# A change to a kernel

A Trainium2 kernel in raw Bass. Each change is traced through the code before it is run; then its result is given, and at the end why.

## The inputs

From the reference program:

~~~python
kernel_name = 'mk_xattn_ffn_d1_seqx_r4_563f42'
~~~

The reference program's inputs, by name, type and shape:

~~~text
x: float32 [8, 256, 256]
ctx_1024: float32 [8, 256, 256]
L0_xattn_igate_w: float32 [8, 768]
L0_xattn_igate_b: float32 [8]
L0_xattn_fgate_w: float32 [8, 768]
L0_xattn_fgate_b: float32 [8]
L0_xattn_ln_scale: float32 [256]
L0_ffn_Wr: float32 [256, 8]
L0_ffn_br: float32 [8]
L0_ffn_W1: float32 [8, 256, 1024]
L0_ffn_b1: float32 [8, 1024]
L0_ffn_W2: float32 [8, 1024, 256]
L0_ffn_b2: float32 [8, 256]
~~~

## The kernel

This version passes the check below. Parts that the changes do not touch are left out, as marked.

~~~python
from contextlib import ExitStack
import concourse.bass as bass
from concourse import mybir
ALU = mybir.AluOpType
ACT = mybir.ActivationFunctionType
AX_X = mybir.AxisListType.X
F32 = mybir.dt.float32
F32R = mybir.dt.float32r
BF16 = mybir.dt.bfloat16
U32 = mybir.dt.uint32
P = 128
MASKED = -1.0e30
DROPPED = 1.0e6
LN_EPS = 1e-5
NORM_EPS = 1e-6
class Link:
    def __init__(self, engine, sem):
        self.engine, self.sem, self.n = engine, sem, 0
    def __call__(self, instruction):
        instruction.then_inc(self.sem, 1)
        self.n += 1
        self.engine.wait_ge(self.sem, self.n)
def build_program(nc, x, ctx, igate_w, igate_b, fgate_w, fgate_b, ln_scale, Wr, br, W1, b1, W2, b2, out):
    NBATCH, S, D = x.shape
    NH = igate_w.shape[0]
    DH = D // NH
    E, _, HID = W1.shape
    N = NBATCH * S
    NT = N // P
    HALVES = S // P
    KC = D // P
    HPC = P // DH
    BH = NBATCH * NH
    CAP = N * 2 // E
    TT = CAP // P
    HJ = HID // P
    DV = DH + 1
    SCALE = float(DH) ** -0.5
    OW = P // 2
    VPAD = OW - DV + 1
    LDG = 4
    NG = NT // LDG
    ROW = D + 4
    TOKEN, FIRST, GATE = D, D + 1, D + 2
    WPIECE = 2 * HID // 4
    PIECES = 2 * KC * HID // WPIECE
    assert HALVES == 2 and KC == 2 and BH == 64 and PIECES == HJ == 8 and TT == 4
# ... lines 48 to 51 left out
    slots = nc.dram_tensor("slots", [E * CAP, ROW], F32).ap()
    parts = nc.dram_tensor("parts", [3, 2, BH, S], BF16).ap()
    both = ExitStack()
    with both:
        def sem(name):
            return both.enter_context(nc.semaphore(name))
        def sb(name, shape, dt, stack=both):
            return stack.enter_context(nc.sbuf_tensor(name, shape, dt))
        def psum(name, shape):
            return both.enter_context(nc.psum_tensor(name, shape, F32))
# ... lines 62 to 65 left out
        ps_x = psum("ps_x", [P, 1024])
        ps_t, ps_r = ps_x[:, 0:512], ps_x[:, 512:1024]
        ident = sb("ident", [P, P], F32)
# ... lines 69 to 72 left out
        first = ExitStack()
        x_all = sb("x_all", [P, NT, D], F32, first)
# ... lines 75 to 83 left out
        o_sb = sb("o_sb", [P, 2, NH * DV], F32, first)
        f_sb = sb("f_sb", [P, NH * DV], F32, first)
        h_sb = sb("h_sb", [P, 2, 2, D], F32, first)
        row = sb("row", [P, 4, 2, ROW], F32, first)
        rowT = sb("rowT", [P, KC, 2 * P], F32, first)
        pad_row = sb("pad_row", [P, ROW], F32, first)
        identb = sb("identb", [P, P], BF16, first)
        mask = sb("mask", [P, 4 * P], BF16, first)
        tri = sb("tri", [P, P], F32, first)
        stri = sb("stri", [P, P], BF16, first)
        ones = sb("ones", [P, P], F32, first)
        ones_b = sb("ones_b", [P, P], BF16, first)
# ... lines 96 to 101 left out
        br_b = sb("br_b", [P, E], F32, first)
        wr_sb = sb("wr_sb", [P, KC, E], F32, first)
# ... lines 104 to 117 left out
        mv_1 = sb("mv_1", [P, 2, 2], F32, first)
        rs_1 = sb("rs_1", [P, 2], F32, first)
        den = sb("den", [P, 2, NH], F32, first)
        iota_e = sb("iota_e", [P, E], F32, first)
        token_id = sb("token_id", [P, NT], U32, first)
        logits = sb("logits", [P, 2, E], F32, first)
        top = sb("top", [P, 2, 8], F32, first)
        topi = sb("topi", [P, 2, 8], U32, first)
        topf = sb("topf", [P, 2, 2], F32, first)
        hot = sb("hot", [P, 2, 2, E], F32, first)
        sel = sb("sel", [P, 2, E], BF16, first)
        before = sb("before", [P, NT + 1, E], BF16, first)
        gdiff = sb("gdiff", [P, 2], F32, first)
        gexp = sb("gexp", [P, 2], F32, first)
        hotrank = sb("hotrank", [P, 2, 2, E], F32, first)
        rank = sb("rank", [P, 2, 2], F32, first)
        over = sb("over", [P, 2, 2], F32, first)
        slot_f = sb("slot_f", [P, 2, 2], F32, first)
        slot_i = sb("slot_i", [P, 2, 4], U32, first)
        early = ExitStack()
# ... lines 138 to 142 left out
        am = sb("am", [BH, 2, S], F32, early)
        mrow = sb("mrow", [BH, S], F32, early)
        part = [sb(f"part{k}", [BH, 2, S], BF16, early) for k in range(3)]
        stat_x = sb("stat_x", [P, NT, 6], F32, early)
        gT = sb("gT", [2 * NH, LDG * P], F32, early)
        early.close()
        decay = sb("decay", [P, 2, NH * P], F32, first)
        cmat = sb("cmat", [P, 2, NH * P], F32, first)
# ... lines 151 to 165 left out
        dve_link, pool_link, act_link = sem("dve_link"), sem("pool_link"), sem("act_link")
# ... lines 167 to 169 left out
        consts = sem("consts")
# ... lines 171 to 183 left out
            sem("log_done"), sem("exp_done"), sem("q_ready"), sem("s_done"), sem("c_ready"), sem("o_done"))
        oT_done, oT_copied = sem("oT_done"), sem("oT_copied")
        state_done, state_ready, f_done, o_taken = sem("state_done"), sem("state_ready"), sem("f_done"), sem("o_taken")
        f_taken = sem("f_taken")
        h_stats, h_rstd, h_normed, x1_ready = sem("h_stats"), sem("h_rstd"), sem("h_normed"), sem("x1_ready")
        x1_out, x1_stats, x1_rstd, row_ready = sem("x1_out"), sem("x1_stats"), sem("x1_rstd"), sem("row_ready")
        row_turned, rowT_ready = sem("row_turned"), sem("rowT_ready")
        router_done, picked, gexp_ready, placed = sem("router_done"), sem("picked"), sem("gexp_ready"), sem("placed")
        rows_out = [sem("rows_out0"), sem("rows_out1")]
# ... lines 193 to 199 left out
        w_phase = sem("w_phase")
        acc_set, acc_in, acc_ready, res_out = sem("acc_set"), sem("acc_in"), sem("acc_ready"), sem("res_out")
        UNITS = NT
        STEPS = UNITS + 9
        NSMALL = 8
        def batch_at(step, lag):
            b = (step - lag) // 2
            return b if (step - lag) % 2 == 0 and 0 <= b < NBATCH else None
        def turn_bank(t):
            bank = (ps_s, ps_s, ps_a, ps_a)[t % 4]
            return bank[:, (t % 2) * 512:(t % 2 + 1) * 512]
        def out_bank(t):
            return (ps_a[:, 0:D], ps_a[:, 512:512 + D], ps_o[:, 0:D], ps_f[:, 0:D])[t]
        block = both.enter_context(nc.Block())
        @block.sync
        def _(sp):
            for g in range(NG):
                sp.dma_start(x_all[:, g * LDG:(g + 1) * LDG, :], x_t[:, g * LDG:(g + 1) * LDG, :]).then_inc(x_in[g], 16)
                sp.dma_start(c_all[:, g * LDG:(g + 1) * LDG, :], ctx_t[:, g * LDG:(g + 1) * LDG, :]).then_inc(c_in[g], 16)
            sp.wait_ge(pad_ready, 1)
            sp.dma_start(slots.rearrange("(t p) r -> p t r", p=P),
                         pad_row[:, :].rearrange("p (a r) -> p a r", a=1).broadcast_to([P, E * TT, ROW])).then_inc(pads_out, 16)
            def load_piece(e, j):
                if e >= 1:
                    sp.wait_ge(w_lo_ready, (e - 1) * PIECES + j + 1)
                if j < PIECES // 2:
                    k, half = j // 2, j % 2
                    src = W1[e, k * P:(k + 1) * P, half * WPIECE:(half + 1) * WPIECE]
                    sp.dma_start(w_raw[:, j, :], src).then_inc(w_in[j], 16)
                else:
                    c = 2 * (j - PIECES // 2)
                    src = W2[e, c * P:(c + 2) * P, :].rearrange("(a p) d -> p a d", p=P)
                    sp.dma_start(w_raw[:, j, :].rearrange("p (a d) -> p a d", a=2), src).then_inc(w_in[j], 16)
# ... lines 233 to 245 left out
            for b in range(NBATCH):
                sp.wait_ge(x1_ready, b + 1)
                sp.dma_start(out_t[:, 2 * b:2 * b + 2, :], x_all[:, 2 * b:2 * b + 2, :]).then_inc(x1_out, 16)
            def load_expert(e):
                if e >= 2:
                    sp.wait_ge(xg_turned, e - 1)
                    sp.wait_ge(weights_ready, e - 1)
                    sp.wait_ge(res_out, 16 * TT * (e - 1))
                sp.dma_start(xg[:, e % 2, :, :], slots[e * CAP:(e + 1) * CAP, :].rearrange("(t p) r -> p t r", p=P)
                             ).then_inc(xg_in[e % 2], 16)
                if e >= 2:
                    sp.wait_ge(acc_ready, TT * (e - 1))
                sp.dma_start(b2_b[:, e % 2, :], b2[e:e + 1, :].broadcast_to([P, D])).then_inc(b2_in[e % 2], 16)
            for s in range(2):
                sp.wait_ge(rows_out[s], 64 * NBATCH // 2)
            load_expert(0)
            load_expert(1)
# ... lines 263 to 268 left out
        def _(pool):
            link = Link(pool, pool_link)
            nc.gpsimd.memset(eps_half[:, :], -0.5)
            link(nc.gpsimd.memset(ident[:, :], 0.0))
            link(nc.gpsimd.affine_select(out=ident[:, :], in_=ident[:, :], compare_op=ALU.not_equal, fill=1.0,
                                         base=0, pattern=[[-1, P]], channel_multiplier=1))
            nc.gpsimd.memset(ones_b[:, :], 1.0)
            nc.gpsimd.memset(ones[:, :], 1.0).then_inc(consts, 1)
            def rstd_x(g):
                sl = slice(g * LDG, (g + 1) * LDG)
                pool.wait_ge(x_stats, g + 1)
                link(nc.gpsimd.tensor_scalar(rs_x[:, sl], mv_x[:, sl, 1], LN_EPS, None, ALU.add))
                nc.gpsimd.tensor_tensor(rs_x[:, sl], rs_x[:, sl], eps_half[:, 0:LDG], ALU.pow).then_inc(x_rstd, 1)
            rstd_x(0)
            nc.gpsimd.memset(tri[:, :], 1.0)
# ... lines 284 to 293 left out
                                    base=1 - P, pattern=[[0, P]], channel_multiplier=1)
            nc.gpsimd.affine_select(out=mask[:, :], in_=mask[:, :], compare_op=ALU.is_ge, fill=MASKED,
                                    base=0, pattern=[[0, 4], [1, P]], channel_multiplier=-1)
            nc.gpsimd.tensor_copy(identb[:, :], ident[:, :])
            nc.gpsimd.iota(pad_row[:, TOKEN:TOKEN + 1].bitcast(U32), pattern=[[0, 1]], base=int(DROPPED),
                           channel_multiplier=0).then_inc(pad_ready, 1)
            nc.gpsimd.iota(token_id[:, :], pattern=[[P, NT]], base=0, channel_multiplier=1)
            nc.gpsimd.iota(iota_e[:, :], pattern=[[1, E]], base=0, channel_multiplier=0,
                           allow_small_or_imprecise_dtypes=True)
            nc.gpsimd.memset(before[:, 0, :], 0.0).then_inc(consts, 1)
            rstd_x(2)
            nc.gpsimd.memset(rows_l[:, :], 1.0).then_inc(rows_set, 1)
            rstd_x(3)
            nc.gpsimd.memset(rows_r[:, :], 1.0).then_inc(rows_set, 1)
            nc.gpsimd.memset(state[:, :, :, :], 0.0)
            nc.gpsimd.memset(q_diag[:, :, :, :, :], 0.0).then_inc(consts, 1)
            link(nc.gpsimd.memset(v_aug[:, :, :], 1.0))
            for g in range(NG):
                pool.wait_ge(c_in[g], 16)
                for t in range(g * LDG, (g + 1) * LDG):
                    nc.gpsimd.tensor_copy(v_aug[:, t, 0:NH * DV].rearrange("p (h n) -> p h n", h=NH)[:, :, 0:DH], c_all[:, t, :].rearrange("p (h d) -> p h d", h=NH)
                                          ).then_inc(v_ready, 1)
            def decayed_keys(b):
                if b >= 2:
                    pool.wait_ge(state_done, b - 1)
                if b == 0:
                    pool.wait_ge(factors_ready, 1)
                nc.gpsimd.tensor_tensor(kdec[:, b % 2, :].rearrange("p (h d) -> p h d", h=NH),
                                        c_all[:, 2 * b, :].rearrange("p (h d) -> p h d", h=NH),
                                        kfac[:, b * NH:(b + 1) * NH].unsqueeze(2).broadcast_to([P, NH, DH]),
                                        ALU.mult).then_inc(kdec_ready, 1)
            decayed_keys(0)
            decayed_keys(1)
            for step in range(STEPS + 1):
                if (b := batch_at(step, -3)) is not None and b >= 2:
                    decayed_keys(b)
                if (b := batch_at(step, 2)) is not None:
                    pool.wait_ge(h_stats, b + 1)
                    link(nc.gpsimd.tensor_scalar(rs_h[:, :], mv_h[:, :, 1], LN_EPS, None, ALU.add))
                    nc.gpsimd.tensor_tensor(rs_h[:, :], rs_h[:, :], eps_half[:, 0:2], ALU.pow).then_inc(h_rstd, 1)
                if (b := batch_at(step, 3)) is not None:
                    hh = h_sb[:, b % 2, :, :]
                    pool.wait_ge(h_normed, b + 1)
                    link(nc.gpsimd.tensor_tensor(hh, hh, lns[:, :].unsqueeze(1).broadcast_to([P, 2, D]), ALU.mult))
                    x1 = x_all[:, 2 * b:2 * b + 2, :]
                    nc.gpsimd.tensor_tensor(x1, hh, x1, ALU.add).then_inc(x1_ready, 1)
                if (b := batch_at(step, 4)) is not None:
                    pool.wait_ge(x1_stats, b + 1)
                    link(nc.gpsimd.tensor_scalar(rs_1[:, :], mv_1[:, :, 1], LN_EPS, None, ALU.add))
                    nc.gpsimd.tensor_tensor(rs_1[:, :], rs_1[:, :], eps_half[:, 0:2], ALU.pow).then_inc(x1_rstd, 1)
                if (b := batch_at(step, 11)) is not None:
                    pool.wait_ge(placed, b + 1)
                    if b == 0:
                        pool.wait_ge(pads_out, 16)
                    for i in range(2):
                        for k in range(2):
                            c = 2 * i + k
                            nc.gpsimd.indirect_dma_start(
                                slots, bass.IndirectOffsetOnAxis(ap=slot_i[:, b % 2, c:c + 1], axis=0),
                                row[:, b % 4, i, :], None, bounds_check=E * CAP - 1, oob_is_err=False,
                            ).then_inc(rows_out[b % 2], 16)
            pool.wait_ge(w_phase, 1)
            nc.gpsimd.memset(acc[:, :, :], 0.0).then_inc(acc_set, 1)
            pool.wait_ge(acc_set, 1)
            pool.wait_ge(x1_out, 16 * NBATCH)
            for e in range(E):
                pool.wait_ge(xg_in[e % 2], 16 * (e // 2 + 1))
                pool.wait_ge(b2_in[e % 2], 16 * (e // 2 + 1))
                if e >= 1:
                    pool.wait_ge(res_out, 16 * TT * e)
                    pool.wait_ge(res_ready, TT * e)
                for t in range(TT):
                    nc.gpsimd.indirect_dma_start(
                        acc[:, t, :], None, out_rows,
                        bass.IndirectOffsetOnAxis(ap=xg[:, e % 2, t, TOKEN:TOKEN + 1].bitcast(U32), axis=0),
                        bounds_check=N - 1, oob_is_err=False).then_inc(acc_in, 16)
                pool.wait_ge(weights_ready, e + 1)
                for t in range(TT):
                    last = nc.gpsimd.tensor_scalar(bias_w[:, t, :], b2_b[:, e % 2, :], gate_w[:, e % 2, t:t + 1], None, ALU.mult)
                link(last)
                pool.wait_ge(acc_in, 16 * TT * (e + 1))
                for t in range(TT):
                    nc.gpsimd.tensor_tensor(acc[:, t, :], acc[:, t, :], bias_w[:, t, :], ALU.add).then_inc(acc_ready, 1)
                for t in range(TT):
                    pool.wait_ge(res_ready, TT * e + t + 1)
                    nc.gpsimd.indirect_dma_start(
                        out_rows, bass.IndirectOffsetOnAxis(ap=xg[:, e % 2, t, TOKEN:TOKEN + 1].bitcast(U32), axis=0),
                        res[:, t, :], None, bounds_check=N - 1, oob_is_err=False).then_inc(res_out, 16)
            pool.wait_ge(res_out, 16 * TT * E)
        @block.scalar
        def _(act):
            link = Link(act, act_link)
            act.dma_start(gw[0:NH, :], igate_w).then_inc(small_in, 16)
            act.dma_start(gw[NH:2 * NH, :], fgate_w).then_inc(small_in, 16)
            act.dma_start(gate_b[:, 0:NH], igate_b.rearrange("(a n) -> a n", a=1).broadcast_to([P, NH])).then_inc(small_in, 16)
            act.dma_start(gate_b[:, NH:2 * NH], fgate_b.rearrange("(a n) -> a n", a=1).broadcast_to([P, NH])).then_inc(small_in, 16)
            act.dma_start(b1_raw[:, :], b1.rearrange("e (j p) -> (e j) p", p=P)).then_inc(small_in, 16)
# ... lines 391 to 393 left out
            def gates_copy(g):
                act.wait_ge(gT_done, g + 1)
                if g >= 1:
                    act.wait_ge(gates_done, g)
                nc.scalar.activation(gT[:, :], ps_r[0:2 * NH, :], ACT.Copy).then_inc(gT_copied, 1)
# ... lines 399 to 414 left out
            def diag_queries(u):
                if u == 0:
                    act.wait_ge(consts, 3)
                if u >= 2:
                    act.wait_ge(s_done, u - 1)
                for j in range(HPC):
                    last = nc.scalar.activation(q_diag[DH * j:DH * (j + 1), u % 2, :, j, :],
                                                xcT[DH * j:DH * (j + 1), u, 0:KC, :], ACT.Copy)
                    last.then_inc(q_ready, 1)
            diag_queries(0)
            for step in range(STEPS + 1):
                if step < UNITS:
                    act.wait_ge(log_done, step + 1)
                    if step >= 2:
                        act.wait_ge(c_ready, step - 1)
                    nc.scalar.activation(decay[:, step % 2, :], ps_a[:, :], ACT.Exp).then_inc(exp_done, 1)
                if step + 1 < UNITS:
                    diag_queries(step + 1)
                if (b := batch_at(step, 7)) is not None:
                    act.wait_ge(row_turned, b + 1)
                    if b >= 1:
                        act.wait_ge(router_done, b)
                    nc.scalar.activation(rowT[:, :, :], ps_t.rearrange("p (k s) -> p k s", k=KC), ACT.Copy).then_inc(rowT_ready, 1)
                if 0 <= step - 1 < UNITS:
                    act.wait_ge(oT_done, step)
# ... lines 440 to 450 left out
                            ACT.Copy).then_inc(state_ready, 1)
                if (b := batch_at(step, 10)) is not None:
                    act.wait_ge(picked, b + 1)
                    nc.scalar.activation(gexp[:, :], gdiff[:, :], ACT.Exp).then_inc(gexp_ready, 1)
                if 0 <= (j := step - 4) < PIECES:
                    act.wait_ge(w_in[j], 16)
                    nc.scalar.activation(w_hi[0][:, j, :], w_raw[:, j, :], ACT.Copy).then_inc(w_hi_ready, 1)
            def x_high(e):
                act.wait_ge(xg_turned, e + 1)
                if e >= 2:
                    act.wait_ge(ffn1_done, HJ * (e - 1))
                nc.scalar.activation(x_hi[:, e % 2, :, :], ps_x[:, :].rearrange("p (k s) -> p k s", k=KC), ACT.Copy
                                     ).then_inc(x_hi_ready, 1)
# ... lines 464 to 483 left out
        def _(dve):
            link = Link(dve, dve_link)
            for g in range(NG):
# ... lines 487 to 495 left out
                for t in tiles:
                    if t >= LDG:
                        dve.wait_ge(xc_turned, t - LDG + 1)
                    nc.vector.tensor_scalar(xn[:, t % LDG, :], x_all[:, t, :], mv_x[:, t, 0:1], rs_x[:, t:t + 1],
                                            ALU.subtract, ALU.mult).then_inc(xn_ready, 1)
                if g == 0:
                    dve.wait_ge(gw_turned, 1)
                    w = 2 * NH
                    nc.vector.tensor_copy(gw_q[:, :, :], ps_t[:, 0:2 * w].rearrange("p (k n) -> p k n", k=KC))
                    nc.vector.tensor_copy(b1_cols[:, :], ps_t[:, 6 * w:6 * w + E * HJ])
                    link(nc.vector.tensor_copy(gw_v[:, :, :], ps_t[:, 4 * w:6 * w].rearrange("p (k n) -> p k n", k=KC)))
                    nc.vector.tensor_tensor(gw_c[:, :, :], ps_t[:, 2 * w:4 * w].rearrange("p (k n) -> p k n", k=KC),
                                            gw_v[:, :, :], ALU.add).then_inc(gw_ready, 1)
            dve.wait_ge(gates_done, NG)
            dve.wait_ge(small_in, 16 * NSMALL)
            link(nc.vector.tensor_tensor(gates[:, :, :], ps_f[:, 0:NT * 2 * NH].rearrange("p (t n) -> p t n", t=NT),
                                         gate_b[:, :].unsqueeze(1).broadcast_to([P, NT, 2 * NH]), ALU.add))
            nc.vector.scalar_tensor_tensor(out=fabs[:, :, :], in0=gates[:, :, NH:2 * NH], scalar=-1.0,
                                           in1=gates[:, :, NH:2 * NH], op0=ALU.mult, op1=ALU.max).then_inc(fabs_ready, 1)
            dve.wait_ge(softplus_ready, 1)
            nc.vector.scalar_tensor_tensor(out=logf[:, :, :], in0=gates[:, :, NH:2 * NH], scalar=0.0, in1=fabs[:, :, :],
                                           op0=ALU.min, op1=ALU.subtract).then_inc(logf_ready, 1)
            dve.wait_ge(csum_done, 1)
            for i in range(2):
# ... lines 520 to 527 left out
            dve.wait_ge(a_copied, 1)
            nc.vector.tensor_tensor_scan(mrow[:, :], am[:, 0, :], am[:, 0, :], -3.0e38, ALU.max, ALU.max).then_inc(m_scanned, 1)
            dve.wait_ge(m_scanned, 1)
            link(nc.vector.tensor_scalar(am[:, 1, :], mrow[:, :], -1.0, None, ALU.mult))
            for k in range(3):
                nc.vector.tensor_copy(part[k][:, :, :], am[:, :, :]).then_inc(parts_ready, 1)
                dve.wait_ge(parts_ready, k + 1)
                if k < 2:
# ... lines 536 to 543 left out
            for step in range(STEPS + 1):
# ... lines 545 to 607 left out
                    last.then_inc(x1_stats, 1)
                if (b := batch_at(step, 5)) is not None:
                    dve.wait_ge(x1_rstd, b + 1)
                    if b >= 4:
                        dve.wait_ge(rows_out[b % 2], 64 * (b // 2 - 1))
                    for i in range(2):
                        last = nc.vector.tensor_scalar(row[:, b % 4, i, 0:D], x_all[:, 2 * b + i, :], mv_1[:, i, 0:1],
                                                       rs_1[:, i:i + 1], ALU.subtract, ALU.mult)
                    last.then_inc(row_ready, 1)
                if (b := batch_at(step, 11)) is not None:
                    dve.wait_ge(router_done, min(b + 2, NBATCH + 1))
                    link(nc.vector.tensor_tensor(hotrank[:, :, :, :], hot[:, :, :, :],
                                                 ps_r[:, 64:64 + 2 * E].rearrange("p (i e) -> p i e", i=2).unsqueeze(2)
                                                 .broadcast_to([P, 2, 2, E]), ALU.mult))
                    link(nc.vector.tensor_reduce(rank[:, :, :], hotrank[:, :, :, :], AX_X, ALU.add))
                    nc.vector.tensor_scalar(over[:, :, :], rank[:, :, :], float(CAP), DROPPED, ALU.is_ge, ALU.mult)
                    link(nc.vector.scalar_tensor_tensor(out=slot_f[:, :, :], in0=topf[:, :, :], scalar=float(CAP),
                                                        in1=rank[:, :, :], op0=ALU.mult, op1=ALU.add))
                    if b >= 2:
                        dve.wait_ge(rows_out[b % 2], 64 * (b // 2))
                    nc.vector.tensor_tensor(slot_i[:, b % 2, :].rearrange("p (i k) -> p i k", i=2), slot_f[:, :, :],
                                            over[:, :, :], ALU.add)
                    dve.wait_ge(gexp_ready, b + 1)
                    rw = row[:, b % 4, :, :]
                    link(nc.vector.tensor_scalar(gdiff[:, :], gexp[:, :], 1.0, None, ALU.add))
                    link(nc.vector.reciprocal(rw[:, :, GATE], gdiff[:, :]))
                    nc.vector.tensor_tensor(rw[:, :, GATE + 1], gexp[:, :], rw[:, :, GATE], ALU.mult)
                    nc.vector.tensor_copy(rw[:, :, FIRST], topf[:, :, 0])
                    nc.vector.tensor_copy(rw[:, :, TOKEN].bitcast(U32), token_id[:, 2 * b:2 * b + 2]).then_inc(placed, 1)
                if (b := batch_at(step, 9)) is not None:
                    dve.wait_ge(router_done, b + 1)
                    if b >= 1:
                        dve.wait_ge(gexp_ready, b)
                        dve.wait_ge(placed, b)
                    link(nc.vector.tensor_tensor(logits[:, :, :], ps_r[:, 0:2 * E].rearrange("p (i e) -> p i e", i=2),
                                                 br_b[:, :].unsqueeze(1).broadcast_to([P, 2, E]), ALU.add))
                    for i in range(2):
                        last = nc.vector.max(top[:, i, :], logits[:, i, :])
                    link(last)
                    for i in range(2):
                        last = nc.vector.max_index(topi[:, i, :], top[:, i, :], logits[:, i, :])
                    nc.vector.tensor_tensor(gdiff[:, :], top[:, :, 1], top[:, :, 0], ALU.subtract)
                    link(last)
                    link(nc.vector.tensor_copy(topf[:, :, :], topi[:, :, 0:2]))
                    link(nc.vector.tensor_tensor(hot[:, :, :, :],
                                                 iota_e[:, :].unsqueeze(1).unsqueeze(1).broadcast_to([P, 2, 2, E]),
                                                 topf[:, :, :].unsqueeze(3).broadcast_to([P, 2, 2, E]), ALU.is_equal))
                    link(nc.vector.tensor_tensor(sel[:, :, :], hot[:, :, 0, :], hot[:, :, 1, :], ALU.add))
                    link(nc.vector.tensor_tensor(before[:, 2 * b + 1, :], before[:, 2 * b, :], sel[:, 0, :], ALU.add))
                    nc.vector.tensor_tensor(before[:, 2 * b + 2, :], before[:, 2 * b + 1, :], sel[:, 1, :], ALU.add
                                            ).then_inc(picked, 1)
                if 0 <= (j := step - 5) < PIECES:
                    dve.wait_ge(w_hi_ready, j + 1)
                    nc.vector.tensor_tensor(w_lo[0][:, j, :], w_raw[:, j, :], w_hi[0][:, j, :].bitcast(F32), ALU.subtract
                                            ).then_inc(w_lo_ready, 1)
            dve.wait_ge(placed, NBATCH)
            nc.vector.memset(gate_w[:, :, :], 0.0).then_inc(w_phase, 1)
            dve.wait_ge(w_phase, 1)
            def x_low(e):
                dve.wait_ge(x_hi_ready, e + 1)
                nc.vector.tensor_tensor(x_lo[:, e % 2, :, :], ps_x[:, :].rearrange("p (k s) -> p k s", k=KC),
                                        x_hi[:, e % 2, :, :].bitcast(F32), ALU.subtract).then_inc(x_lo_ready, 1)
            def slot_weights(e):
                s = e % 2
                dve.wait_ge(xg_in[s], 16 * (e // 2 + 1))
                nc.vector.scalar_tensor_tensor(out=gate_w[:, s, :], in0=xg[:, s, :, FIRST], scalar=float(e),
                                               in1=xg[:, s, :, GATE], op0=ALU.is_equal, op1=ALU.mult)
                link(nc.vector.scalar_tensor_tensor(out=gate_2[:, s, :], in0=xg[:, s, :, FIRST], scalar=float(e),
                                                    in1=xg[:, s, :, GATE + 1], op0=ALU.not_equal, op1=ALU.mult))
                nc.vector.tensor_tensor(gate_w[:, s, :], gate_w[:, s, :], gate_2[:, s, :], ALU.add).then_inc(weights_ready, 1)
            def results(e):
                for t in range(TT):
                    if t == 0:
                        dve.wait_ge(ffn2_done, HJ * (e + 1))
                        if e >= 1:
                            dve.wait_ge(res_out, 16 * TT * e)
                    dve.wait_ge(acc_ready, TT * e + t + 1)
                    nc.vector.scalar_tensor_tensor(out=res[:, t, :], in0=out_bank(t), scalar=gate_w[:, e % 2, t:t + 1],
                                                   in1=acc[:, t, :], op0=ALU.mult, op1=ALU.add).then_inc(res_ready, 1)
            x_low(0)
            slot_weights(0)
            for g in range(E * HJ):
# ... lines 690 to 692 left out
                if e + 1 < E:
                    dve.wait_ge(w_hi_ready, PIECES * (e + 1) + j + 1)
                    nc.vector.tensor_tensor(w_lo[(e + 1) % 2][:, j, :], w_raw[:, j, :], w_hi[(e + 1) % 2][:, j, :].bitcast(F32),
                                            ALU.subtract).then_inc(w_lo_ready, 1)
# ... lines 697 to 706 left out
        def _(pe):
            mm = nc.tensor.matmul
            pe.wait_ge(consts, 1)
            w = 2 * NH
            def turn_weights():
                pe.wait_ge(small_in, 16 * NSMALL)
                for c in range(6):
                    nc.tensor.transpose(ps_t[:, c * w:(c + 1) * w], gw[:, c * P:(c + 1) * P], ident[0:w, 0:w])
                nc.tensor.transpose(ps_t[:, 6 * w:6 * w + E * HJ], b1_raw[:, :], ident[0:E * HJ, 0:E * HJ]
                                    ).then_inc(gw_turned, 1)
            def turn(t):
                pe.wait_ge(xn_ready, t + 1)
                pe.wait_ge(c_in[t // LDG], 16)
                if t >= 4:
                    pe.wait_ge(xc_copied, t - 3)
                bank = turn_bank(t)
                for k in range(KC):
                    nc.tensor.transpose(bank[:, (KC + k) * P:(KC + k + 1) * P], c_all[:, t, k * P:(k + 1) * P], ident[:, :])
                for k in range(KC):
                    last = nc.tensor.transpose(bank[:, k * P:(k + 1) * P], xn[:, t % LDG, k * P:(k + 1) * P], ident[:, :])
                last.then_inc(xc_turned, 1)
            def gate_product(g):
                pe.wait_ge(xc_copied, (g + 1) * LDG)
                if g >= 1:
                    pe.wait_ge(gT_copied, g)
                for c in range(2 * KC):
                    lhs = gw_q[:, c, :] if c < KC else gw_c[:, c - KC, :]
                    last = mm(ps_r[0:w, :], lhs, xcT[:, g * LDG:(g + 1) * LDG, c, :], start=(c == 0), stop=(c == 2 * KC - 1))
                last.then_inc(gT_done, 1)
            def gate_turn(g):
                pe.wait_ge(gT_copied, g + 1)
                for t in range(LDG):
                    last = nc.tensor.transpose(ps_f[:, (g * LDG + t) * w:(g * LDG + t + 1) * w], gT[:, t * P:(t + 1) * P],
                                               ident[0:w, 0:w])
                last.then_inc(gates_done, 1)
            for t in range(NT):
                turn(t)
                if t == 1:
                    turn_weights()
                if t == 2 * LDG - 1:
                    pe.wait_ge(gw_ready, 1)
# ... lines 748 to 754 left out
            pe.wait_ge(logf_ready, 1)
            pe.wait_ge(consts, 2)
            mm(ps_t[:, 0:NT * NH], tri[:, :], logf[:, :, :].rearrange("p t h -> p (t h)"), start=True, stop=False,
               skip_group_check=True)
            mm(ps_t[:, 0:NT * NH].rearrange("p (b i h) -> p b i h", i=2, h=NH)[:, :, 1, :], ones[:, :],
               logf[:, :, :].rearrange("p (b i) h -> p b i h", i=2)[:, :, 0, :], start=False, stop=True,
               skip_group_check=True).then_inc(csum_done, 1)
            pe.wait_ge(acol_ready, 1)
            for i in range(2):
# ... lines 764 to 770 left out
            pe.wait_ge(mtok_ready, 1)
            mm(ps_o[:, 0:BH], last_row[:, :], mtok[:, 0, :], start=True, stop=True).then_inc(ref_ready, 1)
            def log_decay(u):
                b, i = divmod(u, 2)
# ... lines 775 to 787 left out
            def scores(u):
                pe.wait_ge(q_ready, HPC * (u + 1))
                if u >= 1:
                    pe.wait_ge(c_ready, u)
                for k in range(KC):
                    last = mm(ps_s[:, k * 512:(k + 1) * 512], xcT[:, u, KC + k, :],
                              q_diag[:, u % 2, k, :, :].rearrange("p j s -> p (j s)"), start=True, stop=True)
                last.then_inc(s_done, 1)
            def attend(u):
                pe.wait_ge(c_ready, u + 1)
                pe.wait_ge(v_ready, u + 1)
                if u >= 1:
                    pe.wait_ge(oT_copied, u)
                for h in range(NH):
                    at, col = OW * (h % 2), (h // 2) * P
                    last = mm(ps_o[at:at + OW, col:col + P], v_aug[:, u, h * DV:h * DV + OW], cmat[:, u % 2, h * P:(h + 1) * P],
                              start=True, stop=True, skip_group_check=True)
                last.then_inc(oT_done, 1)
            def turn_back(u):
                pe.wait_ge(oT_copied, u + 1)
                if u >= 1:
                    pe.wait_ge(o_taken, u)
                turned = (u + 1 - 7) // 2 + 1
                if turned >= 1:
                    pe.wait_ge(rowT_ready, turned)
                for m in range(NH // 2):
                    last = nc.tensor.transpose(ps_t[:, m * P:(m + 1) * P], oT_sb[:, m * P:(m + 1) * P], ident[:, :])
                last.then_inc(o_done, 1)
            for step in range(STEPS + 1):
                if step < UNITS:
                    log_decay(step)
                if (b := batch_at(step, 7)) is not None:
                    pe.wait_ge(row_ready, b + 1)
                    if b >= 1:
                        pe.wait_ge(rowT_ready, b)
                    pe.wait_ge(o_taken, min(step - 1, UNITS))
                    for k in range(KC):
                        for i in range(2):
                            last = nc.tensor.transpose(ps_t[:, (2 * k + i) * P:(2 * k + i + 1) * P],
                                                       row[:, b % 4, i, k * P:(k + 1) * P], ident[:, :])
                    last.then_inc(row_turned, 1)
                ranked, routed = batch_at(step, 11), batch_at(step, 9)
                if ranked is not None:
                    b = ranked
                    pe.wait_ge(picked, b + 1)
                    if b >= 1:
                        pe.wait_ge(placed, b)
                    for i in range(2):
                        mm(ps_r[:, 64 + i * E:64 + (i + 1) * E], stri[:, :], sel[:, i, :], start=True, stop=False)
                        last = mm(ps_r[:, 64 + i * E:64 + (i + 1) * E], ones_b[:, :], before[:, 2 * b + i, :], start=False, stop=True)
                if routed is not None:
                    b = routed
                    pe.wait_ge(rowT_ready, b + 1)
                    if b >= 1:
                        pe.wait_ge(picked, b)
                    for i in range(2):
                        for k in range(KC):
                            last = mm(ps_r[:, i * E:(i + 1) * E], rowT[:, k, i * P:(i + 1) * P], wr_sb[:, k, :],
                                      start=(k == 0), stop=(k == KC - 1))
                if ranked is not None or routed is not None:
                    last.then_inc(router_done, 1)
                if 0 <= step - 1 < UNITS:
                    attend(step - 1)
# ... lines 851 to 854 left out
                if (b := batch_at(step, 0)) is not None:
                    pe.wait_ge(kdec_ready, b + 1)
                    pe.wait_ge(v_ready, 2 * b + 2)
                    if b >= 1:
                        pe.wait_ge(f_taken, b)
                    for k in range(KC):
                        n = HPC * DV
# ... lines 862 to 870 left out
            def turn_slots(e):
                pe.wait_ge(xg_in[e % 2], 16 * (e // 2 + 1))
                if e >= 1:
                    pe.wait_ge(x_lo_ready, e)
                else:
                    pe.wait_ge(placed, NBATCH)
                for k in range(KC):
                    for t in range(TT):
                        last = nc.tensor.transpose(ps_x[:, k * CAP + t * P:k * CAP + (t + 1) * P],
                                                   xg[:, e % 2, t, k * P:(k + 1) * P], ident[:, :])
                last.then_inc(xg_turned, 1)
# ... lines 882 to 912 left out
            LAG = 2
# ... lines 914 to 920 left out
_INS = ["x", "ctx_1024", "L0_xattn_igate_w", "L0_xattn_igate_b", "L0_xattn_fgate_w", "L0_xattn_fgate_b",
        "L0_xattn_ln_scale", "L0_ffn_Wr", "L0_ffn_br", "L0_ffn_W1", "L0_ffn_b1", "L0_ffn_W2", "L0_ffn_b2"]
_OUTS = [((8, 256, 256), "float32")]
def kernel(**inputs):
# ... lines 925 to 930 left out
    for name in _INS:
        a = _np.ascontiguousarray(inputs[name])
        arrays[f"in_{name}_dram"] = a
        args.append(nc.dram_tensor(f"in_{name}_dram", a.shape, _mybir.dt.from_np(a.dtype), kind="ExternalInput").ap())
    for i, (shape, dtype) in enumerate(_OUTS):
        dt = _mybir.dt.from_np(_np.dtype(dtype))
        args.append(nc.dram_tensor(f"out_{i}_dram", shape, dt, kind="ExternalOutput").ap())
# ... lines 938 to 942 left out
~~~

## The check

Each version is built for the chip and then run in the instruction-level simulator with its race detector on. The run must end, and the outputs must be finite and agree with the reference within bounds. A version can fail by a data race, a semaphore race, a deadlock, NaN or inf, wrong values, a read of memory that it has not written, or a refusal by the build. The simulator fills memory that was never written with NaN and refuses most reads of bytes that still belong to an earlier tile. The race detector takes semaphore waits and drains, with what follows from them, as order. Queue order serves between TensorE's matmuls and transposes, except in the row-tile case below; on another engine it does not order a compute instruction's write after an earlier compute instruction's read, whatever the distance. It also counts as data races, when nothing orders them, two engines on one PSUM bank and 32-partition quadrant, reads included; two matmuls from different row tiles of one tiling mode into one bank and quadrant; and two Pool instructions in which different Q7 cores both read or both write the same 16 partitions, the cores being counted from each operand's start partition. A wait on an engine's compute instruction covers its earlier compute instructions. Most reads of SBUF or PSUM bytes last written under another tensor's name are refused, padding included.

## Change 1, to the kernel above

~~~diff
--- before.py
+++ after.py
@@ -41,6 +41,7 @@
     LDG = 4
     NG = NT // LDG
     ROW = D + 4
+    ROWS = 5
     TOKEN, FIRST, GATE = D, D + 1, D + 2
     WPIECE = 2 * HID // 4
     PIECES = 2 * KC * HID // WPIECE
@@ -84,7 +85,7 @@
         o_sb = sb("o_sb", [P, 2, NH * DV], F32, first)
         f_sb = sb("f_sb", [P, NH * DV], F32, first)
         h_sb = sb("h_sb", [P, 2, 2, D], F32, first)
-        row = sb("row", [P, 4, 2, ROW], F32, first)
+        row = sb("row", [P, ROWS, 2, ROW], F32, first)
         rowT = sb("rowT", [P, KC, 2 * P], F32, first)
         pad_row = sb("pad_row", [P, ROW], F32, first)
         identb = sb("identb", [P, P], BF16, first)
@@ -123,12 +124,12 @@
         logits = sb("logits", [P, 2, E], F32, first)
         top = sb("top", [P, 2, 8], F32, first)
         topi = sb("topi", [P, 2, 8], U32, first)
-        topf = sb("topf", [P, 2, 2], F32, first)
-        hot = sb("hot", [P, 2, 2, E], F32, first)
+        topf = sb("topf", [P, 2, 2, 2], F32, first)
+        hot = sb("hot", [P, 2, 2, 2, E], F32, first)
         sel = sb("sel", [P, 2, E], BF16, first)
         before = sb("before", [P, NT + 1, E], BF16, first)
-        gdiff = sb("gdiff", [P, 2], F32, first)
-        gexp = sb("gexp", [P, 2], F32, first)
+        gdiff = sb("gdiff", [P, 2, 2], F32, first)
+        gexp = sb("gexp", [P, 2, 2], F32, first)
         hotrank = sb("hotrank", [P, 2, 2, E], F32, first)
         rank = sb("rank", [P, 2, 2], F32, first)
         over = sb("over", [P, 2, 2], F32, first)
@@ -144,7 +145,7 @@
         mrow = sb("mrow", [BH, S], F32, early)
         part = [sb(f"part{k}", [BH, 2, S], BF16, early) for k in range(3)]
         stat_x = sb("stat_x", [P, NT, 6], F32, early)
-        gT = sb("gT", [2 * NH, LDG * P], F32, early)
+        gT = am[0:2 * NH, :, :].rearrange("p q s -> p (q s)")
         early.close()
         decay = sb("decay", [P, 2, NH * P], F32, first)
         cmat = sb("cmat", [P, 2, NH * P], F32, first)
@@ -184,7 +185,7 @@
             sem("log_done"), sem("exp_done"), sem("q_ready"), sem("s_done"), sem("c_ready"), sem("o_done"))
         oT_done, oT_copied = sem("oT_done"), sem("oT_copied")
         state_done, state_ready, f_done, o_taken = sem("state_done"), sem("state_ready"), sem("f_done"), sem("o_taken")
-        f_taken = sem("f_taken")
+        f_taken, hot_ranked = sem("f_taken"), sem("hot_ranked")
         h_stats, h_rstd, h_normed, x1_ready = sem("h_stats"), sem("h_rstd"), sem("h_normed"), sem("x1_ready")
         x1_out, x1_stats, x1_rstd, row_ready = sem("x1_out"), sem("x1_stats"), sem("x1_rstd"), sem("row_ready")
         row_turned, rowT_ready = sem("row_turned"), sem("rowT_ready")
@@ -200,7 +201,7 @@
         w_phase = sem("w_phase")
         acc_set, acc_in, acc_ready, res_out = sem("acc_set"), sem("acc_in"), sem("acc_ready"), sem("res_out")
         UNITS = NT
-        STEPS = UNITS + 9
+        STEPS = UNITS + 10
         NSMALL = 8
         def batch_at(step, lag):
             b = (step - lag) // 2
@@ -270,10 +271,10 @@
             link = Link(pool, pool_link)
             nc.gpsimd.memset(eps_half[:, :], -0.5)
             link(nc.gpsimd.memset(ident[:, :], 0.0))
-            link(nc.gpsimd.affine_select(out=ident[:, :], in_=ident[:, :], compare_op=ALU.not_equal, fill=1.0,
-                                         base=0, pattern=[[-1, P]], channel_multiplier=1))
+            nc.gpsimd.affine_select(out=ident[:, :], in_=ident[:, :], compare_op=ALU.not_equal, fill=1.0,
+                                         base=0, pattern=[[-1, P]], channel_multiplier=1).then_inc(consts, 1)
             nc.gpsimd.memset(ones_b[:, :], 1.0)
-            nc.gpsimd.memset(ones[:, :], 1.0).then_inc(consts, 1)
+            nc.gpsimd.memset(ones[:, :], 1.0)
             def rstd_x(g):
                 sl = slice(g * LDG, (g + 1) * LDG)
                 pool.wait_ge(x_stats, g + 1)
@@ -294,6 +295,7 @@
                                     base=1 - P, pattern=[[0, P]], channel_multiplier=1)
             nc.gpsimd.affine_select(out=mask[:, :], in_=mask[:, :], compare_op=ALU.is_ge, fill=MASKED,
                                     base=0, pattern=[[0, 4], [1, P]], channel_multiplier=-1)
+            pool.wait_ge(consts, 1)
             nc.gpsimd.tensor_copy(identb[:, :], ident[:, :])
             nc.gpsimd.iota(pad_row[:, TOKEN:TOKEN + 1].bitcast(U32), pattern=[[0, 1]], base=int(DROPPED),
                            channel_multiplier=0).then_inc(pad_ready, 1)
@@ -341,7 +343,7 @@
                     pool.wait_ge(x1_stats, b + 1)
                     link(nc.gpsimd.tensor_scalar(rs_1[:, :], mv_1[:, :, 1], LN_EPS, None, ALU.add))
                     nc.gpsimd.tensor_tensor(rs_1[:, :], rs_1[:, :], eps_half[:, 0:2], ALU.pow).then_inc(x1_rstd, 1)
-                if (b := batch_at(step, 11)) is not None:
+                if (b := batch_at(step, 12)) is not None:
                     pool.wait_ge(placed, b + 1)
                     if b == 0:
                         pool.wait_ge(pads_out, 16)
@@ -350,7 +352,7 @@
                             c = 2 * i + k
                             nc.gpsimd.indirect_dma_start(
                                 slots, bass.IndirectOffsetOnAxis(ap=slot_i[:, b % 2, c:c + 1], axis=0),
-                                row[:, b % 4, i, :], None, bounds_check=E * CAP - 1, oob_is_err=False,
+                                row[:, b % ROWS, i, :], None, bounds_check=E * CAP - 1, oob_is_err=False,
                             ).then_inc(rows_out[b % 2], 16)
             pool.wait_ge(w_phase, 1)
             nc.gpsimd.memset(acc[:, :, :], 0.0).then_inc(acc_set, 1)
@@ -451,8 +453,8 @@
                             ACT.Copy).then_inc(state_ready, 1)
                 if (b := batch_at(step, 10)) is not None:
                     act.wait_ge(picked, b + 1)
-                    nc.scalar.activation(gexp[:, :], gdiff[:, :], ACT.Exp).then_inc(gexp_ready, 1)
-                if 0 <= (j := step - 4) < PIECES:
+                    nc.scalar.activation(gexp[:, b % 2, :], gdiff[:, b % 2, :], ACT.Exp).then_inc(gexp_ready, 1)
+                if 0 <= (j := step - 1) < PIECES:
                     act.wait_ge(w_in[j], 16)
                     nc.scalar.activation(w_hi[0][:, j, :], w_raw[:, j, :], ACT.Copy).then_inc(w_hi_ready, 1)
             def x_high(e):
@@ -498,7 +500,7 @@
                         dve.wait_ge(xc_turned, t - LDG + 1)
                     nc.vector.tensor_scalar(xn[:, t % LDG, :], x_all[:, t, :], mv_x[:, t, 0:1], rs_x[:, t:t + 1],
                                             ALU.subtract, ALU.mult).then_inc(xn_ready, 1)
-                if g == 0:
+                if g == 1:
                     dve.wait_ge(gw_turned, 1)
                     w = 2 * NH
                     nc.vector.tensor_copy(gw_q[:, :, :], ps_t[:, 0:2 * w].rearrange("p (k n) -> p k n", k=KC))
@@ -608,55 +610,57 @@
                     last.then_inc(x1_stats, 1)
                 if (b := batch_at(step, 5)) is not None:
                     dve.wait_ge(x1_rstd, b + 1)
-                    if b >= 4:
-                        dve.wait_ge(rows_out[b % 2], 64 * (b // 2 - 1))
-                    for i in range(2):
-                        last = nc.vector.tensor_scalar(row[:, b % 4, i, 0:D], x_all[:, 2 * b + i, :], mv_1[:, i, 0:1],
+                    if b >= ROWS:
+                        dve.wait_ge(rows_out[(b - ROWS) % 2], 64 * ((b - ROWS) // 2 + 1))
+                    for i in range(2):
+                        last = nc.vector.tensor_scalar(row[:, b % ROWS, i, 0:D], x_all[:, 2 * b + i, :], mv_1[:, i, 0:1],
                                                        rs_1[:, i:i + 1], ALU.subtract, ALU.mult)
                     last.then_inc(row_ready, 1)
                 if (b := batch_at(step, 11)) is not None:
                     dve.wait_ge(router_done, min(b + 2, NBATCH + 1))
-                    link(nc.vector.tensor_tensor(hotrank[:, :, :, :], hot[:, :, :, :],
+                    nc.vector.tensor_tensor(hotrank[:, :, :, :], hot[:, b % 2, :, :, :],
                                                  ps_r[:, 64:64 + 2 * E].rearrange("p (i e) -> p i e", i=2).unsqueeze(2)
-                                                 .broadcast_to([P, 2, 2, E]), ALU.mult))
+                                                 .broadcast_to([P, 2, 2, E]), ALU.mult).then_inc(hot_ranked, 1)
+                if (b := batch_at(step, 9)) is not None:
+                    dve.wait_ge(router_done, b + 1)
+                    if b >= 2:
+                        dve.wait_ge(gexp_ready, b - 1)
+                        dve.wait_ge(placed, b - 1)
+                    link(nc.vector.tensor_tensor(logits[:, :, :], ps_r[:, 0:2 * E].rearrange("p (i e) -> p i e", i=2),
+                                                 br_b[:, :].unsqueeze(1).broadcast_to([P, 2, E]), ALU.add))
+                    for i in range(2):
+                        last = nc.vector.max(top[:, i, :], logits[:, i, :])
+                    link(last)
+                    for i in range(2):
+                        last = nc.vector.max_index(topi[:, i, :], top[:, i, :], logits[:, i, :])
+                    nc.vector.tensor_tensor(gdiff[:, b % 2, :], top[:, :, 1], top[:, :, 0], ALU.subtract)
+                    link(last)
+                    link(nc.vector.tensor_copy(topf[:, b % 2, :, :], topi[:, :, 0:2]))
+                    link(nc.vector.tensor_tensor(hot[:, b % 2, :, :, :],
+                                                 iota_e[:, :].unsqueeze(1).unsqueeze(1).broadcast_to([P, 2, 2, E]),
+                                                 topf[:, b % 2, :, :].unsqueeze(3).broadcast_to([P, 2, 2, E]), ALU.is_equal))
+                    link(nc.vector.tensor_tensor(sel[:, :, :], hot[:, b % 2, :, 0, :], hot[:, b % 2, :, 1, :], ALU.add))
+                    link(nc.vector.tensor_tensor(before[:, 2 * b + 1, :], before[:, 2 * b, :], sel[:, 0, :], ALU.add))
+                    nc.vector.tensor_tensor(before[:, 2 * b + 2, :], before[:, 2 * b + 1, :], sel[:, 1, :], ALU.add
+                                            ).then_inc(picked, 1)
+                if (b := batch_at(step, 11)) is not None:
+                    dve.wait_ge(hot_ranked, b + 1)
                     link(nc.vector.tensor_reduce(rank[:, :, :], hotrank[:, :, :, :], AX_X, ALU.add))
                     nc.vector.tensor_scalar(over[:, :, :], rank[:, :, :], float(CAP), DROPPED, ALU.is_ge, ALU.mult)
-                    link(nc.vector.scalar_tensor_tensor(out=slot_f[:, :, :], in0=topf[:, :, :], scalar=float(CAP),
+                    link(nc.vector.scalar_tensor_tensor(out=slot_f[:, :, :], in0=topf[:, b % 2, :, :], scalar=float(CAP),
                                                         in1=rank[:, :, :], op0=ALU.mult, op1=ALU.add))
                     if b >= 2:
                         dve.wait_ge(rows_out[b % 2], 64 * (b // 2))
                     nc.vector.tensor_tensor(slot_i[:, b % 2, :].rearrange("p (i k) -> p i k", i=2), slot_f[:, :, :],
                                             over[:, :, :], ALU.add)
                     dve.wait_ge(gexp_ready, b + 1)
-                    rw = row[:, b % 4, :, :]
-                    link(nc.vector.tensor_scalar(gdiff[:, :], gexp[:, :], 1.0, None, ALU.add))
-                    link(nc.vector.reciprocal(rw[:, :, GATE], gdiff[:, :]))
-                    nc.vector.tensor_tensor(rw[:, :, GATE + 1], gexp[:, :], rw[:, :, GATE], ALU.mult)
-                    nc.vector.tensor_copy(rw[:, :, FIRST], topf[:, :, 0])
+                    rw = row[:, b % ROWS, :, :]
+                    link(nc.vector.tensor_scalar(gdiff[:, b % 2, :], gexp[:, b % 2, :], 1.0, None, ALU.add))
+                    link(nc.vector.reciprocal(rw[:, :, GATE], gdiff[:, b % 2, :]))
+                    nc.vector.tensor_tensor(rw[:, :, GATE + 1], gexp[:, b % 2, :], rw[:, :, GATE], ALU.mult)
+                    nc.vector.tensor_copy(rw[:, :, FIRST], topf[:, b % 2, :, 0])
                     nc.vector.tensor_copy(rw[:, :, TOKEN].bitcast(U32), token_id[:, 2 * b:2 * b + 2]).then_inc(placed, 1)
-                if (b := batch_at(step, 9)) is not None:
-                    dve.wait_ge(router_done, b + 1)
-                    if b >= 1:
-                        dve.wait_ge(gexp_ready, b)
-                        dve.wait_ge(placed, b)
-                    link(nc.vector.tensor_tensor(logits[:, :, :], ps_r[:, 0:2 * E].rearrange("p (i e) -> p i e", i=2),
-                                                 br_b[:, :].unsqueeze(1).broadcast_to([P, 2, E]), ALU.add))
-                    for i in range(2):
-                        last = nc.vector.max(top[:, i, :], logits[:, i, :])
-                    link(last)
-                    for i in range(2):
-                        last = nc.vector.max_index(topi[:, i, :], top[:, i, :], logits[:, i, :])
-                    nc.vector.tensor_tensor(gdiff[:, :], top[:, :, 1], top[:, :, 0], ALU.subtract)
-                    link(last)
-                    link(nc.vector.tensor_copy(topf[:, :, :], topi[:, :, 0:2]))
-                    link(nc.vector.tensor_tensor(hot[:, :, :, :],
-                                                 iota_e[:, :].unsqueeze(1).unsqueeze(1).broadcast_to([P, 2, 2, E]),
-                                                 topf[:, :, :].unsqueeze(3).broadcast_to([P, 2, 2, E]), ALU.is_equal))
-                    link(nc.vector.tensor_tensor(sel[:, :, :], hot[:, :, 0, :], hot[:, :, 1, :], ALU.add))
-                    link(nc.vector.tensor_tensor(before[:, 2 * b + 1, :], before[:, 2 * b, :], sel[:, 0, :], ALU.add))
-                    nc.vector.tensor_tensor(before[:, 2 * b + 2, :], before[:, 2 * b + 1, :], sel[:, 1, :], ALU.add
-                                            ).then_inc(picked, 1)
-                if 0 <= (j := step - 5) < PIECES:
+                if 0 <= (j := step - 2) < PIECES:
                     dve.wait_ge(w_hi_ready, j + 1)
                     nc.vector.tensor_tensor(w_lo[0][:, j, :], w_raw[:, j, :], w_hi[0][:, j, :].bitcast(F32), ALU.subtract
                                             ).then_inc(w_lo_ready, 1)
@@ -741,7 +745,7 @@
                 last.then_inc(gates_done, 1)
             for t in range(NT):
                 turn(t)
-                if t == 1:
+                if t == 3:
                     turn_weights()
                 if t == 2 * LDG - 1:
                     pe.wait_ge(gw_ready, 1)
@@ -824,14 +828,12 @@
                     for k in range(KC):
                         for i in range(2):
                             last = nc.tensor.transpose(ps_t[:, (2 * k + i) * P:(2 * k + i + 1) * P],
-                                                       row[:, b % 4, i, k * P:(k + 1) * P], ident[:, :])
+                                                       row[:, b % ROWS, i, k * P:(k + 1) * P], ident[:, :])
                     last.then_inc(row_turned, 1)
                 ranked, routed = batch_at(step, 11), batch_at(step, 9)
                 if ranked is not None:
                     b = ranked
                     pe.wait_ge(picked, b + 1)
-                    if b >= 1:
-                        pe.wait_ge(placed, b)
                     for i in range(2):
                         mm(ps_r[:, 64 + i * E:64 + (i + 1) * E], stri[:, :], sel[:, i, :], start=True, stop=False)
                         last = mm(ps_r[:, 64 + i * E:64 + (i + 1) * E], ones_b[:, :], before[:, 2 * b + i, :], start=False, stop=True)
~~~

### Trace

1. The hunks in order.
 - `ROWS = 5` is added, and `row` goes from 4 to 5 slots.
 - `topf`, `hot`, `gdiff` and `gexp` gain a leading axis of 2, indexed `b % 2`.
 - `gT` becomes a view of `am[0:2 * NH]`.
 - Semaphore `hot_ranked` is new, and `STEPS` goes from 25 to 26.
 - The first `consts` increment moves from the `ones` memset to the `ident` affine_select, and Pool waits for it before `identb`.
 - The row scatter goes from lag 11 to lag 12.
 - ACT uses slotted `gexp`; `w_hi[0]` pieces go from step-4 to step-1.
 - The DVE copies of `gw_q`, `b1_cols` and `gw_v` move from g 0 to g 1.
 - DVE's row reuse wait is rewritten for `ROWS` slots. Its lag 11 block is split around lag 9, with lag 9 waits loosened from b to b-1. `w_lo[0]` goes from step-5 to step-2.
 - PE's `turn_weights` moves from t 1 to t 3, PE reads `b % ROWS`, and ranked loses `wait_ge(placed, b)`.

2. Sizes: BH=64 and NBATCH=8 give NH=8; S=256, D=256, NT=16, CAP=512, E=8. `row` grows by 2·260·4 = 2080 bytes and `hot` by 128; the others are tiny. `gT` gives back 2048 in `early`. The total cannot be formed from the printed lines.

3. Does `gT` fit and stay ordered inside `am`? `am` is [64, 2, 256], so rows 0:16 flatten to [16, 512] = [2NH, LDG·P]. ACT writes it in `gates_copy`; PE reads it in `gate_turn`. The data later put in `am` comes after `gates_done` NG, `gates`, `logf_ready` and `csum_done`, and PE's later work covers its `gate_turn` reads. The lines writing `am[:, 0, :]` are left out, but their data depends on that chain. `am[:, 1, :]` is written by DVE after `m_scanned`. All bytes carry the name `am`. `gT` was the last `early` tensor, so no other early offset depends on it.

4. Is `consts` at 1 enough for PE's first use? PE needs only `ident` for the transposes, and affine_select carries the increment. `ones`, `tri`, `identb` and `before` are covered by `wait_ge(consts, 2)`, since the `before` memset comes later on Pool. Could a hidden Pool line around `tri` read `ident` unordered? `rstd_x(0)` links a later Pool instruction first, which covers the affine_select. `identb` has its own wait. Increments stay 1, 2, 3, all from Pool.

5. Could moving the weight turn deadlock? PE does turn(0..3), then `turn_weights`, then turn(4..7), then waits `gw_ready` 1. DVE at g=1 writes xn 4..7 after `xc_turned` 1..4, then waits `gw_turned`, which PE gives after turn(3) and before turn(4). DVE then gives `gw_ready`. No cycle among the printed lines. DVE reads `ps_t` while PE turns into `ps_s`/`ps_a`, which are other banks.

6. Row slots: batch b writes slot b%5 at step 2b+5.
 - b=5 (step 15): `rows_out[0] >= 64`, batch 0.
 - b=6 (step 17): `rows_out[1] >= 64`, batch 1.
 - b=7 (step 19): `rows_out[0] >= 128`, batches 0 and 2.

 Could batch 2's increments meet the wait for 64? Batch 2 is `placed` at DVE step 15, after the lag 5 block in that step. Its scatter is therefore issued only after the wait. The same holds for batch 3 at step 17 and batch 4 at step 19. The Trainium skill page on DMA warns that two DMAs in flight on one semaphore can fill each other's count; the full multiple with nothing newer issued avoids that.

7. Scatter at lag 12: batch 0 at step 12, batch 7 at step 26, which `range(27)` includes. DVE at step 2b+5 needs the scatter from Pool step 2b+2, whose h_stats, x1_stats and placed waits concern DVE steps no later than 2b+2. The `slot_i` wait at DVE step 2b+11 needs Pool step 2b+8. Neither closes a cycle. At step 26 the printed blocks of PE, DVE and ACT are guarded off.

8. Router counts: step 9 gives 1, step 11 gives 2, step 23 gives 8, step 25 gives 9. At step 11 DVE waits for 2, does hotrank(0) from `hot[0]`, then picks batch 1 into `hot[1]`, then ranks batch 0. The `sel` write for batch 1 must follow PE's reads for ranked 0: `router_done` 2 comes after both products of the step. It closes.

9. With `placed` gone, may PE overwrite `ps_r` while DVE reads it? Ranked b waits `picked` b+1. At DVE step 2b+9 hotrank(b-1) is issued before the instruction that increments `picked` to b+1, and the logits read is linked before it. A wait on an engine's compute instruction covers its earlier compute instructions. For b=7 at step 25: `picked` 8, and hotrank(6) was at step 23. For b=0 there is no earlier hotrank. Routed b follows ranked b-1 on PE in the same step, so it is covered too.

10. Slot reuse by batch B at lag 9: waits `gexp_ready` B-1 and `placed` B-1, both naming batch B-2. ACT's read of `gdiff[B%2]`, DVE's reciprocal, the FIRST copy from `topf` and the hotrank read of `hot` all precede that `placed`. For B=2 both waits are 1. ACT overwriting `gexp[B%2]` waits `picked` B+1, issued after batch B-2's tail at step 2B+7. In the tail of batch A, writing `gdiff[A%2]` follows `gexp_ready` A+1.

11. Single buffers: `hotrank(b)` overwrites what the linked reduce of b-1 read. Reduce(b) waits `hot_ranked` b+1. `rank`, `over`, `slot_f`, `top`, `topi` and `logits` are rewritten only after later links that cover their reads. Shapes: `hot[:, b % 2]` is [P,2,2,E], matching the `ps_r` broadcast; `topf` unsqueezed at 3 matches `iota_e`.

12. Earlier `w_hi[0]`: ACT at step 1 waits `w_in[0]`, DVE at step 2 waits `w_hi_ready` 1. j=7 falls at steps 8 and 9. The first expert's loads are not shown (lines 233 to 245), but no printed wait in them depends on later steps. Reloading `w_raw` still waits `w_lo_ready`.

13. Phase change: the `acc` memset waits `w_phase`, after all `placed` but not after the last scatters, now issued at step 26. Whether `acc` lies over `row` or `slot_i` depends on hidden allocations (lines 151 to 165). `row` keeps its start, while later tensors of `first` shift by 2080 bytes or a little more. Nothing printed shows an overlap. `xg` loads wait for full `rows_out` of 256 each.

14. No printed line yields a fault. The riskiest new access is PE's `ps_r` write without `placed`, closed by `pe.wait_ge(picked, b + 1)` behind the hoisted hotrank. Residual doubt is the hidden layout and space. The forecast is a pass.

Verdict before the run: it passes the check (chance of passing: 80 in 100).

### Result

The version passed the check.

## Why change 1 passed

A near version failed with a data race:

~~~text
PsumBankConflict: PSUM bank conflict (core 0): PE WRITE(ps_x) and the earlier DVE READ(ps_x) both use PSUM bank 7, partitions 0-31, and nothing orders them: the earlier instruction is DVE instruction #342 and engine PE is only synchronized with DVE instructions through #341.
Prior Instruction I-2422 : DVE TensorTensor wait:S[router_done]>=5 out=[dt.float32@hotrank_set:[[32, 128], [1, 32]]] in=[dt.float32@hot_set+32:[[64, 128], [1, 32]], dt.float32@ps_x_set+560:[[1024, 128], [8, 2], [0, 2], [1, 8]]] op=AluOpType.mult  update:S[dve_link]++1
[cut]
~~~

From that version to this one (the hunks that bear on the fault; 2 others are left out):

~~~diff
--- before.py
+++ after.py
@@ -186,5 +186,5 @@
         oT_done, oT_copied = sem("oT_done"), sem("oT_copied")
         state_done, state_ready, f_done, o_taken = sem("state_done"), sem("state_ready"), sem("f_done"), sem("o_taken")
-        f_taken = sem("f_taken")
+        f_taken, hot_ranked = sem("f_taken"), sem("hot_ranked")
         h_stats, h_rstd, h_normed, x1_ready = sem("h_stats"), sem("h_rstd"), sem("h_normed"), sem("x1_ready")
         x1_out, x1_stats, x1_rstd, row_ready = sem("x1_out"), sem("x1_stats"), sem("x1_rstd"), sem("row_ready")
@@ -621,4 +617,9 @@
                                                        rs_1[:, i:i + 1], ALU.subtract, ALU.mult)
                     last.then_inc(row_ready, 1)
+                if (b := batch_at(step, 11)) is not None:
+                    dve.wait_ge(router_done, min(b + 2, NBATCH + 1))
+                    nc.vector.tensor_tensor(hotrank[:, :, :, :], hot[:, b % 2, :, :, :],
+                                                 ps_r[:, 64:64 + 2 * E].rearrange("p (i e) -> p i e", i=2).unsqueeze(2)
+                                                 .broadcast_to([P, 2, 2, E]), ALU.mult).then_inc(hot_ranked, 1)
                 if (b := batch_at(step, 9)) is not None:
                     dve.wait_ge(router_done, b + 1)
@@ -644,8 +645,5 @@
                                             ).then_inc(picked, 1)
                 if (b := batch_at(step, 11)) is not None:
-                    dve.wait_ge(router_done, min(b + 2, NBATCH + 1))
-                    link(nc.vector.tensor_tensor(hotrank[:, :, :, :], hot[:, b % 2, :, :, :],
-                                                 ps_r[:, rank_at(b):rank_at(b) + 2 * E].rearrange("p (i e) -> p i e", i=2).unsqueeze(2)
-                                                 .broadcast_to([P, 2, 2, E]), ALU.mult))
+                    dve.wait_ge(hot_ranked, b + 1)
                     link(nc.vector.tensor_reduce(rank[:, :, :], hotrank[:, :, :, :], AX_X, ALU.add))
                     nc.vector.tensor_scalar(over[:, :, :], rank[:, :, :], float(CAP), DROPPED, ALU.is_ge, ALU.mult)
@@ -837,17 +835,15 @@
                     b = ranked
                     pe.wait_ge(picked, b + 1)
-                    if b >= 2:
-                        pe.wait_ge(placed, b - 1)
-                    for i in range(2):
-                        mm(ps_r[:, rank_at(b) + i * E:rank_at(b) + (i + 1) * E], stri[:, :], sel[:, i, :], start=True, stop=False)
-                        last = mm(ps_r[:, rank_at(b) + i * E:rank_at(b) + (i + 1) * E], ones_b[:, :], before[:, 2 * b + i, :], start=False, stop=True)
+                    for i in range(2):
+                        mm(ps_r[:, 64 + i * E:64 + (i + 1) * E], stri[:, :], sel[:, i, :], start=True, stop=False)
+                        last = mm(ps_r[:, 64 + i * E:64 + (i + 1) * E], ones_b[:, :], before[:, 2 * b + i, :], start=False, stop=True)
                 if routed is not None:
                     b = routed
                     pe.wait_ge(rowT_ready, b + 1)
-                    if b >= 2:
-                        pe.wait_ge(picked, b - 1)
+                    if b >= 1:
+                        pe.wait_ge(picked, b)
                     for i in range(2):
                         for k in range(KC):
-                            last = mm(ps_r[:, logits_at(b) + i * E:logits_at(b) + (i + 1) * E], rowT[:, k, i * P:(i + 1) * P], wr_sb[:, k, :],
+                            last = mm(ps_r[:, i * E:(i + 1) * E], rowT[:, k, i * P:(i + 1) * P], wr_sb[:, k, :],
                                       start=(k == 0), stop=(k == KC - 1))
                 if ranked is not None or routed is not None:
~~~

The riskiest place is `ps_r`, bank 7. With `placed` removed, PE's ranked products may overwrite the bank while DVE still reads it.

Ranked b waits `pe.wait_ge(picked, b + 1)`. DVE issues hotrank(b-1) in step 2b+9, ahead of the lag 9 block whose last instruction raises `picked` to b+1. A wait on an engine's compute instruction covers its earlier compute instructions, so both the hotrank read and the logits read are complete. Routed b follows ranked b-1, which waited for `picked` b.

The near version kept hotrank below the lag 9 block. Its message names DVE #342, waiting `router_done` 5, reading `hot_set+32` and `ps_x_set+560`. That is b=3, since `min(b + 2, NBATCH + 1)` is then 5 and `hot` slot 1 starts at 32; `rank_at` is not printed, and the offset makes `rank_at(3)` 48. PE was synchronized through #341, likely the `before` add that raises `picked` to 5. The PE writer is not named. It is likely ranked 4 at step 19, whose `placed` wait was only 3, meaning batch 2's tail.

Using different columns for alternate batches could not help. The check's rule, matched by the Trainium skill page on PSUM, is bank and quadrant, not address. In the kernel before the change, `pe.wait_ge(placed, b)` covered the read.

The trace in hindsight. The forecast was right. Step 9 decided it, placing hotrank(b-1) before the `picked` increment that ranked b awaits; step 14 named that access. Recounted: `row` grows by 2·260·4 = 2080 bytes; `router_done` ends at 9; the row waits are 64, 64, 128; the last scatter is at step 26. Step 3 (writers of `am[:, 0, :]`), step 4 (Pool lines near `tri`), step 12 (first expert's loads), and steps 2 and 13 (space and layout) rested partly on left-out lines. The pass settles those doubts for this check only; a chip run is not run.

To carry over. When a cross-engine wait on a PSUM bank is replaced by one on an earlier semaphore, check that every read or write of that bank and quadrant by the other engine is issued before the compute instruction of that same engine that raises it, or is covered by another wait; different columns in the bank give no protection.
